# A change to a kernel

A Trainium2 kernel in Tile for eight cores. Each change is traced through the code before it is run; then its result is given, and at the end why.

## The inputs

From the reference program:

~~~python
kernel_name = 'mk_sandwich_d1_jaxref_r8_ac9704'
~~~

The reference program's inputs, by name, type and shape, before any split over the cores:

~~~text
L0_attn_x: bfloat16 [16, 512, 128]
L0_attn_Wq: bfloat16 [128, 512]
L0_attn_Wk: bfloat16 [128, 512]
L0_attn_Wv: bfloat16 [128, 512]
L0_attn_Wo: bfloat16 [512, 128]
L0_ffn_w1_w: bfloat16 [512, 128]
L0_ffn_w1_s: bfloat16 [512]
L0_ffn_w2_w: bfloat16 [512, 128]
L0_ffn_w2_s: bfloat16 [512]
L0_ffn_h1_w: bfloat16 [512, 512]
L0_ffn_h1_s: bfloat16 [512]
L0_ffn_h2_w: bfloat16 [512, 512]
L0_ffn_h2_s: bfloat16 [512]
L0_ffn_w3_w: bfloat16 [128, 512]
L0_ffn_w3_s: bfloat16 [128]
~~~

## The kernel

This version passes the check below.

~~~python
import numpy as np
import ml_dtypes
import concourse.bass as bass
import concourse.tile as tile
from concourse import mybir
BF = mybir.dt.bfloat16
F = mybir.dt.float32
AF = mybir.ActivationFunctionType
OP = mybir.AluOpType
GAMMA = 0.99
EPS = 1e-5
ACT_P = (
    (("As", 0), ("Ms", 0), ("A2", 0)),
    (("As", 0), ("Ms", 0), ("A2", 0), ("Ms", 1)),
)
NB = 2
T = 512
def input_shard_spec():
    return {"L0_attn_x": (("core_a", "core_b", "hbm"), None, None)}
def _tables():
    p = np.arange(128)
    j = np.arange(4)
    eps2 = EPS * GAMMA ** (-2.0 * (4 * p[:, None] + j[None, :]))
    ginv = GAMMA ** (-1.0 * (p[:, None] + 128 * j[None, :]))
    gt = np.broadcast_to(GAMMA ** np.arange(T)[None, :], (128, T))
    return np.ascontiguousarray(np.concatenate([eps2, ginv, gt], axis=1).astype(np.float32))
def kernel(tc, ins, outs):
    nc = tc.nc
    out = outs[0]
    x = ins["L0_attn_x"]
    tab_d = nc.inline_tensor(_tables(), name="ktab")
    from contextlib import ExitStack
    with ExitStack() as es:
        cp = es.enter_context(tc.sbuf_pool(name="const", bufs=1))
        wp = es.enter_context(tc.sbuf_pool(name="work", bufs=2))
        pp = es.enter_context(tc.psum_pool(name="pp", bufs=2))
        def sc_pair():
            return pp.tile([128, 1024], F, name="sc")
        def gn_bank(dt=F):
            return pp.tile([128, 512 if dt == F else 1024], dt, name="gn" if dt == F else "gnb", tag="gn", bufs=4)
        xn = cp.tile([128, NB, 4, 128], BF, name="xn")
        tab = cp.tile([128, 8 + T], F, name="tab")
        wqkv = cp.tile([128, 3, 512], BF, name="wqkv")
        Wo = cp.tile([128, 4, 128], BF, name="Wo")
        nc.sync.dma_start(out=xn[:, 0], in_=x[0].rearrange("(p j) d -> p j d", j=4))
        nc.scalar.dma_start(out=wqkv[:, 0], in_=ins["L0_attn_Wq"][:, :])
        nc.sync.dma_start(out=wqkv[:, 1], in_=ins["L0_attn_Wk"][:, :])
        nc.sync.dma_start(out=wqkv[:, 2], in_=ins["L0_attn_Wv"][:, :])
        nc.sync.dma_start(out=tab[:], in_=tab_d[:])
        nc.sync.dma_start(out=xn[:, 1], in_=x[1].rearrange("(p j) d -> p j d", j=4))
        raw = {}
        raw_h = cp.tile([128, 2, 4, 512], BF, name="raw_h", tag="every0")
        for n, ko, ki in (("w1", 4, 1), ("w2", 4, 1), ("h1", 4, 4), ("h2", 4, 4), ("w3", 1, 4)):
            w = raw_h[:, int(n[1]) - 1] if n in ("h1", "h2") else cp.tile([128, ko, ki * 128], BF, name="raw_" + n)[:]
            nc.sync.dma_start(out=w, in_=ins[f"L0_ffn_{n}_w"].rearrange("(k p) i -> p k i", p=128))
            sv = cp.tile([128, ko], BF, name="s_" + n)
            nc.sync.dma_start(out=sv[:], in_=ins[f"L0_ffn_{n}_s"].rearrange("(k p) -> p k", p=128))
            raw[n] = (w, sv, ko, ki)
        nc.sync.dma_start(out=Wo[:], in_=ins["L0_attn_Wo"].rearrange("(g p) d -> p g d", p=128))
        eps2 = tab[:, 0:4]
        ginv = tab[:, 4:8]
        gt = tab[:, 8:8 + T]
        eps1 = cp.tile([128, 4], F, name="eps1")
        nc.vector.memset(eps1[:], EPS)
        mhalf = cp.tile([128, 4], F, name="mhalf")
        nc.vector.memset(mhalf[:], -0.5)
        warm = cp.tile([128, 4], F, name="warm")
        nc.gpsimd.tensor_tensor(warm[:], eps1[:], mhalf[:], op=OP.pow)
        ident = cp.tile([128, 128], BF, name="ident")
        m_le = cp.tile([128, 128], BF, name="m_le")
        m_lt = cp.tile([128, 128], BF, name="m_lt")
        m_bd = cp.tile([128, 128], BF, name="m_bd")
        for m in (ident, m_le, m_lt, m_bd):
            nc.vector.memset(m[:], 1.0)
        tri = dict(pattern=[[1, 128]], fill=0.0, base=0, channel_multiplier=-1)
        nc.gpsimd.affine_select(ident[:], ident[:], compare_op=OP.is_equal, **tri)
        nc.gpsimd.affine_select(m_le[:], m_le[:], compare_op=OP.is_ge, **tri)
        nc.gpsimd.affine_select(m_lt[:], m_lt[:], compare_op=OP.is_gt, **tri)
        bd3 = m_bd[:].rearrange("p (b r) -> p b r", r=32)
        nc.gpsimd.affine_select(bd3, bd3, pattern=[[-32, 4], [0, 32]], compare_op=OP.is_ge, fill=0.0, base=0, channel_multiplier=1)
        nc.gpsimd.affine_select(bd3, bd3, pattern=[[32, 4], [0, 32]], compare_op=OP.is_ge, fill=0.0, base=31, channel_multiplier=-1)
        wT = {}
        def prep_scale(n, k0, k1):
            w, sv, ko, ki = raw[n]
            for k in range(k0, k1):
                if ki * ko > 4:
                    nc.vector.tensor_scalar(w[:, k], w[:, k], sv[:, k:k + 1], None, op0=OP.mult)
                else:
                    nc.gpsimd.tensor_tensor(w[:, k], w[:, k], sv[:, k:k + 1].broadcast_to([128, ki * 128]), op=OP.mult)
        def prep_tr(n, i0, per, eng):
            w, sv, ko, ki = raw[n]
            if n not in wT:
                wT[n] = cp.tile([128, ki, ko * 128], BF, name="T_" + n)
            ps = gn_bank(BF)
            for i in range(i0, i0 + per):
                for k in range(ko):
                    c = ((i - i0) * ko + k) * 128
                    nc.tensor.transpose(ps[:, c:c + 128], w[:, k, i * 128:(i + 1) * 128], ident[:])
            dst = wT[n][:, i0:i0 + per].rearrange("p a b -> p (a b)")
            if eng:
                nc.vector.tensor_copy(dst, ps[:, 0:512])
            else:
                nc.scalar.copy(dst, ps[:, 0:512])
        def all_prep():
            prep_scale("w1", 0, 4)
            prep_scale("w2", 0, 4)
            yield
            prep_tr("w1", 0, 1, 1)
            prep_scale("w3", 0, 1)
            yield
            prep_tr("w2", 0, 1, 0)
            prep_scale("h1", 0, 2)
            yield
            prep_tr("w3", 0, 4, 1)
            prep_scale("h1", 2, 4)
            yield
            for i in range(4):
                prep_tr("h1", i, 1, i % 2)
                prep_scale("h2", i, i + 1)
                yield
            for i in range(4):
                prep_tr("h2", i, 1, i % 2)
                yield
        def rstd_of(mv, eps_ap, name):
            r = wp.tile([128, 4], F, name=name)
            ea = eps1[:] if eps_ap is None else eps_ap
            nc.gpsimd.tensor_tensor(r[:], mv[:, :, 1], ea, op=OP.add)
            nc.gpsimd.tensor_tensor(r[:], r[:], mhalf[:], op=OP.pow)
            return r
        def stats(src4, name):
            st = wp.tile([128, 4, 6], F, name=name + "_st")
            mv = wp.tile([128, 4, 2], F, name=name + "_mv")
            for j in range(4):
                nc.vector.bn_stats(st[:, j], src4[:, j])
                nc.vector.bn_aggr(mv[:, j], st[:, j])
            return mv
        def norm_steps(src4, name, dst_view):
            mv = stats(src4, name)
            r = rstd_of(mv, None, name + "_r")
            yield
            xh = wp.tile([128, 4, 128], BF, name=name + "_xh")
            for j in range(4):
                nc.vector.tensor_scalar(xh[:, j], src4[:, j], mv[:, j, 0:1], r[:, j:j + 1], op0=OP.subtract, op1=OP.mult)
            ps = gn_bank(BF)
            for j in range(4):
                nc.tensor.transpose(ps[:, j * 128:(j + 1) * 128], xh[:, j], ident[:])
            yield
            nc.vector.tensor_copy(dst_view, ps[:, 0:512].rearrange("d (j p) -> d j p", j=4))
            yield
        class Unit:
            def __init__(self, b, g, xT, oT):
                self.b, self.g, self.xT, self.oT = b, g, xT, oT
                self.acts = ACT_P[(b * 4 + g) % len(ACT_P)]
            def pT(self):
                gc = slice(self.g * 128, (self.g + 1) * 128)
                out = []
                for w in range(2):
                    ps = gn_bank()
                    nc.tensor.matmul(ps[:], wqkv[:, w, gc], self.xT[:], start=True, stop=True)
                    t = wp.tile([128, T], BF, name="qkT"[w] + "T", bufs=3)
                    nc.scalar.copy(t[:], ps[:])
                    out.append(t)
                self.qT, self.kT = out
            def pN(self):
                gc = slice(self.g * 128, (self.g + 1) * 128)
                gb = ginv.unsqueeze(2).broadcast_to([128, 4, 128])
                out = []
                for w in (1, 2, 0):
                    ps = gn_bank()
                    for i in range(4):
                        nc.tensor.matmul(ps[:, i * 128:(i + 1) * 128], self.xT[:, i * 128:(i + 1) * 128], wqkv[:, w, gc], start=True, stop=True, skip_group_check=True)
                    t = wp.tile([128, 4, 128], BF, name="qkv"[w] + "n", bufs=3)
                    pv = ps[:].rearrange("p (i d) -> p i d", i=4)
                    if w == 2:
                        nc.vector.tensor_tensor(t[:], pv, gb, op=OP.mult)
                    else:
                        nc.scalar.copy(t[:], pv)
                    if w == 1:
                        self.kw = wp.tile([128, 4, 128], BF, name="kw", bufs=3)
                        nc.gpsimd.tensor_tensor(self.kw[:], t[:], gb, op=OP.mult)
                    out.append(t)
                self.kn, self.vn, self.qn = out
            def state(self, lh, rh, name):
                ps = gn_bank()
                for i in range(3):
                    for n in range(i, 3):
                        nc.tensor.matmul(ps[:, n * 128:(n + 1) * 128], lh[:, i], rh[:, i],
                                         start=(i == 0 and n == 0), stop=True, skip_group_check=True)
                t = wp.tile([128, 3, 128], BF, name=name)
                nc.vector.tensor_tensor(t[:], ps[:, 0:384].rearrange("p (n d) -> p n d", n=3),
                                        m_bd[:].unsqueeze(1).broadcast_to([128, 3, 128]), op=OP.mult)
                return t
            def scores(self, lT, rT, strict, nm, bufs):
                t = wp.tile([128, 4, 4, 128], BF, name=nm, bufs=bufs)
                for hp in range(2):
                    ps = sc_pair()
                    for i in range(4):
                        for h in (2 * hp, 2 * hp + 1):
                            c = (h % 2) * 512 + i * 128
                            nc.tensor.matmul(ps[:, c:c + 128],
                                             lT[32 * h:32 * h + 32, i * 128:(i + 1) * 128],
                                             rT[32 * h:32 * h + 32, i * 128:(i + 1) * 128],
                                             start=True, stop=True, skip_group_check=True)
                    bv = ps[:].rearrange("p (s t) -> p s t", t=128)
                    tv = t[:, 2 * hp:2 * hp + 2].rearrange("p h s t -> p (h s) t")
                    if (nm, hp) in self.acts:
                        nc.scalar.copy(tv, bv)
                        nc.gpsimd.affine_select(tv, tv, pattern=[[0, 8], [1, 128]],
                                                compare_op=OP.is_gt if strict else OP.is_ge,
                                                fill=0.0, base=0, channel_multiplier=-1)
                    else:
                        nc.vector.tensor_tensor(tv, bv, (m_lt if strict else m_le)[:].unsqueeze(1).broadcast_to([128, 8, 128]), op=OP.mult)
                return t
            def intra(self, bank, lh, mat):
                for i in range(4):
                    for h in range(4):
                        nc.tensor.matmul(bank[32 * h:32 * h + 32, i * 128:(i + 1) * 128], lh[:, i, h * 32:h * 32 + 32], mat[:, h, i],
                                         start=False, stop=True, skip_group_check=True)
            def inter(self, bank, S, R, first):
                for i in range(1, 4):
                    nc.tensor.matmul(bank[:, i * 128:(i + 1) * 128], S[:, i - 1], R[:, i * 128:(i + 1) * 128],
                                     start=(first and i == 1), stop=True, skip_group_check=True)
            def sA(self):
                self.As = self.scores(self.kT, self.qT, False, "As", 3)
            def sM(self):
                self.Ms = self.scores(self.qT, self.kT, True, "Ms", 2)
            def sA2(self):
                self.A2 = self.scores(self.qT, self.wT, False, "A2", 2)
            def sCS(self):
                self.Ss = self.state(self.kn, self.kw, "Ss")
                self.Cs = self.state(self.qn, self.vn, "Cs")
            def sG(self):
                self.Gs = self.state(self.kn, self.Yn, "Gs")
            def sw(self):
                wb = gn_bank()
                self.inter(wb, self.Ss, self.qT, True)
                self.intra(wb, self.kw, self.As)
                self.wT = wp.tile([128, T], BF, name="wT")
                nc.vector.tensor_tensor(self.wT[:], wb[:], gt, op=OP.mult)
            def sY(self):
                yb = gn_bank()
                for i in range(1, 4):
                    nc.tensor.matmul(yb[:, i * 128:(i + 1) * 128], self.kT[:, i * 128:(i + 1) * 128], self.Cs[:, i - 1],
                                     start=(i == 1), stop=True, skip_group_check=True)
                for i in range(4):
                    for h in range(4):
                        nc.tensor.matmul(yb[:, i * 128 + h * 32:i * 128 + h * 32 + 32], self.Ms[:, h, i], self.vn[:, i, h * 32:h * 32 + 32],
                                         start=False, stop=True, skip_group_check=True)
                self.Yn = wp.tile([128, 4, 128], BF, name="Yn")
                nc.scalar.mul(self.Yn[:].rearrange("p i d -> p (i d)"), yb[:], -1.0)
            def so(self):
                bank = gn_bank()
                self.inter(bank, self.Cs, self.wT, True)
                self.inter(bank, self.Gs, self.qT, False)
                self.intra(bank, self.Yn, self.As)
                self.intra(bank, self.vn, self.A2)
                nc.scalar.copy(self.oT[:, self.g], bank[:])
        def post_steps(b, oT, res):
            ps = gn_bank()
            for j in range(4):
                for g in range(4):
                    nc.tensor.matmul(ps[:, j * 128:(j + 1) * 128],
                                     oT[:, g].rearrange("p (t j) -> p j t", j=4)[:, j], Wo[:, g],
                                     start=(g == 0), stop=(g == 3))
            yield
            y4 = ps[:].rearrange("p (j d) -> p j d", j=4)
            mv = stats(y4, "ln2")
            r = rstd_of(mv, eps2, "ln2_r")
            yield
            yl = wp.tile([128, 4, 128], BF, name="yl")
            for j in range(4):
                nc.vector.tensor_scalar(yl[:, j], y4[:, j], mv[:, j, 0:1], r[:, j:j + 1], op0=OP.subtract, op1=OP.mult)
            x2 = wp.tile([128, 4, 128], F, name="x2")
            nc.vector.tensor_tensor(x2[:], yl[:], xn[:, b], op=OP.add)
            x2T = wp.tile([128, T], BF, name="x2T")
            yield
            yield from norm_steps(x2, "ln3", x2T[:].rearrange("d (j p) -> d j p", j=4))
            h0 = wp.tile([128, 4, T], BF, name="h0", bufs=1)
            for k in range(4):
                p1, p2 = gn_bank(), gn_bank()
                for nm, p in (("w1", p1), ("w2", p2)):
                    nc.tensor.matmul(p[:], wT[nm][:, 0, k * 128:(k + 1) * 128], x2T[:], start=True, stop=True)
                g = wp.tile([128, T], BF, name="silu")
                nc.scalar.activation(g[:], p1[:], AF.Silu)
                nc.vector.tensor_tensor(h0[:, k], p2[:], g[:], op=OP.mult)
                yield
            cur = h0
            for n in ("h1", "h2"):
                nx = wp.tile([128, 4, T], BF, name="act_" + n, bufs=1)
                for k in range(4):
                    p = gn_bank()
                    for i in range(4):
                        nc.tensor.matmul(p[:], wT[n][:, i, k * 128:(k + 1) * 128], cur[:, i], start=(i == 0), stop=(i == 3))
                    nc.scalar.activation(nx[:, k], p[:], AF.Gelu)
                    yield
                cur = nx
            ps = gn_bank()
            for j in range(4):
                for i in range(4):
                    nc.tensor.matmul(ps[:, j * 128:(j + 1) * 128], cur[:, i, j * 128:(j + 1) * 128], wT["w3"][:, i],
                                     start=(i == 0), stop=(i == 3))
            y4 = ps[:].rearrange("p (j d) -> p j d", j=4)
            mv = stats(y4, "ln4")
            r = rstd_of(mv, None, "ln4_r")
            yield
            yl = wp.tile([128, 4, 128], BF, name="yl4")
            for j in range(4):
                nc.vector.tensor_scalar(yl[:, j], y4[:, j], mv[:, j, 0:1], r[:, j:j + 1], op0=OP.subtract, op1=OP.mult)
            final = cp.tile([128, 4, 128], BF, name=f"final{b}")
            nc.vector.tensor_tensor(final[:], yl[:], x2[:], op=OP.add)
            res.append(final)
            yield
        every = [cp.tile([128, 8, 512], BF, name=f"every{b}", tag=f"every{b}") for b in range(NB)]
        def send(b, final):
            with tc.collective(replica_groups=[list(range(8))], shared_outs=[every[b][:]], sems=1) as cc:
                (recv,) = cc.sems
                cc.remote_dma_broadcast_einops(every[b][:], final[:].rearrange("p j d -> p (j d)"), remote_sem=recv, repeat="R p f -> S p R f")
                cc.wait_inc(recv, 16, acquire=[every[b][:]])
            ov = out.rearrange("(r b) (p j) d -> p r b (j d)", b=NB, j=4)
            for r in range(0, 8, 4):
                nc.sync.dma_start(out=ov[:, r:r + 4, b], in_=every[b][:, r:r + 4])
        xTs = [wp.tile([128, T], BF, name="xT") for _ in range(NB)]
        oTs = [wp.tile([128, 4, T], BF, name="oT") for _ in range(NB)]
        U = [Unit(b, g, xTs[b], oTs[b]) for b in range(NB) for g in range(4)]
        ln1 = [norm_steps(xn[:, b], "ln1", xTs[b][:].rearrange("d (p j) -> d j p", j=4)) for b in range(NB)]
        done = []
        prep = all_prep()
        post = post_steps(0, oTs[0], done)
        side = [None]
        per = (0, 2, 2, 2, 1, 1, 2, 2)
        def run_side(k):
            for _ in range(k):
                if side[0] is not None and next(side[0], "end") == "end":
                    side[0] = None
        ET = mybir.EngineType
        with tc.manual_schedule(engines={ET.PE, ET.Activation, ET.DVE, ET.Pool}):
            for _ in ln1[0]:
                pass
            U[0].pT()
            U[0].pN()
            next(ln1[1])
            U[0].sA()
            next(ln1[1])
            U[1].pT()
            U[0].sM()
            next(ln1[1])
            U[0].sCS()
            U[1].pN()
            for n in range(8):
                if n == 1:
                    side[0] = prep
                has1, has2 = n + 1 < 8, n + 2 < 8
                if has1:
                    U[n + 1].sA()
                U[n].sw()
                if n > 0:
                    U[n - 1].so()
                if n == 4:
                    side[0] = post
                run_side(per[n])
                if has1:
                    U[n + 1].sM()
                U[n].sY()
                if has1:
                    U[n + 1].sCS()
                run_side(per[n])
                U[n].sA2()
                if has2:
                    U[n + 2].pT()
                U[n].sG()
                if has2:
                    U[n + 2].pN()
                run_side(per[n])
            U[7].so()
            run_side(100)
        send(0, done[0])
        for _ in post_steps(1, oTs[1], done):
            pass
        send(1, done[1])
~~~

## The check

Each version is built for the chip and then run in the instruction-level simulator with its race detector on. The run must end, and the outputs must be finite and agree with the reference within bounds. A version can fail by a data race, a semaphore race, a deadlock, NaN or inf, wrong values, a read of memory that it has not written, or a refusal by the build. The simulator fills memory that was never written with NaN and refuses most reads of bytes that still belong to an earlier tile. Tile gives a tile its slot at its first write; tiles of one tag take their slots in the order in which the code first writes them, while other ready work may be reordered; a deadlock over slots is found when the kernel is built. The race detector takes semaphore waits and drains, with what follows from them, as order. Queue order serves between TensorE's matmuls and transposes, except in the row-tile case below; on another engine it does not order a compute instruction's write after an earlier compute instruction's read, whatever the distance. It also counts as data races, when nothing orders them, two engines on one PSUM bank and 32-partition quadrant, reads included; two matmuls from different row tiles of one tiling mode into one bank and quadrant; and two Pool instructions in which different Q7 cores both read or both write the same 16 partitions, the cores being counted from each operand's start partition. A wait on an engine's compute instruction covers its earlier compute instructions. Most reads of SBUF or PSUM bytes last written under another tensor's name are refused, padding included.

## Change 1, to the kernel above

~~~diff
--- before.py
+++ after.py
@@ -20,7 +20,7 @@
 def _tables():
     p = np.arange(128)
     j = np.arange(4)
-    eps2 = EPS * GAMMA ** (-2.0 * (4 * p[:, None] + j[None, :]))
+    eps2 = EPS * GAMMA ** (-2.0 * (2 * p[:, None] + 256 * (j // 2)[None, :] + (j % 2)[None, :]))
     ginv = GAMMA ** (-1.0 * (p[:, None] + 128 * j[None, :]))
     gt = np.broadcast_to(GAMMA ** np.arange(T)[None, :], (128, T))
     return np.ascontiguousarray(np.concatenate([eps2, ginv, gt], axis=1).astype(np.float32))
@@ -38,21 +38,21 @@
             return pp.tile([128, 1024], F, name="sc")
         def gn_bank(dt=F):
             return pp.tile([128, 512 if dt == F else 1024], dt, name="gn" if dt == F else "gnb", tag="gn", bufs=4)
-        xn = cp.tile([128, NB, 4, 128], BF, name="xn")
+        xn = cp.tile([128, NB, 2, 2, 128], BF, name="xn")
         tab = cp.tile([128, 8 + T], F, name="tab")
         wqkv = cp.tile([128, 3, 512], BF, name="wqkv")
         Wo = cp.tile([128, 4, 128], BF, name="Wo")
-        nc.sync.dma_start(out=xn[:, 0], in_=x[0].rearrange("(p j) d -> p j d", j=4))
+        xv = x.rearrange("b (h p j) d -> p b h j d", h=2, j=2)
+        nc.sync.dma_start(out=xn[:, 0], in_=xv[:, 0])
         nc.scalar.dma_start(out=wqkv[:, 0], in_=ins["L0_attn_Wq"][:, :])
         nc.sync.dma_start(out=wqkv[:, 1], in_=ins["L0_attn_Wk"][:, :])
         nc.sync.dma_start(out=wqkv[:, 2], in_=ins["L0_attn_Wv"][:, :])
         nc.sync.dma_start(out=tab[:], in_=tab_d[:])
-        nc.sync.dma_start(out=xn[:, 1], in_=x[1].rearrange("(p j) d -> p j d", j=4))
+        nc.sync.dma_start(out=xn[:, 1], in_=xv[:, 1])
         raw = {}
-        raw_h = cp.tile([128, 2, 4, 512], BF, name="raw_h", tag="every0")
         for n, ko, ki in (("w1", 4, 1), ("w2", 4, 1), ("h1", 4, 4), ("h2", 4, 4), ("w3", 1, 4)):
-            w = raw_h[:, int(n[1]) - 1] if n in ("h1", "h2") else cp.tile([128, ko, ki * 128], BF, name="raw_" + n)[:]
-            nc.sync.dma_start(out=w, in_=ins[f"L0_ffn_{n}_w"].rearrange("(k p) i -> p k i", p=128))
+            w = cp.tile([128, ko, ki * 128], BF, name="raw_" + n)
+            nc.sync.dma_start(out=w[:], in_=ins[f"L0_ffn_{n}_w"].rearrange("(k p) i -> p k i", p=128))
             sv = cp.tile([128, ko], BF, name="s_" + n)
             nc.sync.dma_start(out=sv[:], in_=ins[f"L0_ffn_{n}_s"].rearrange("(k p) -> p k", p=128))
             raw[n] = (w, sv, ko, ki)
@@ -66,6 +66,8 @@
         nc.vector.memset(mhalf[:], -0.5)
         warm = cp.tile([128, 4], F, name="warm")
         nc.gpsimd.tensor_tensor(warm[:], eps1[:], mhalf[:], op=OP.pow)
+        zero = cp.tile([128, 512], BF, name="zero")
+        nc.vector.memset(zero[:], 0.0)
         ident = cp.tile([128, 128], BF, name="ident")
         m_le = cp.tile([128, 128], BF, name="m_le")
         m_lt = cp.tile([128, 128], BF, name="m_lt")
@@ -73,12 +75,14 @@
         for m in (ident, m_le, m_lt, m_bd):
             nc.vector.memset(m[:], 1.0)
         tri = dict(pattern=[[1, 128]], fill=0.0, base=0, channel_multiplier=-1)
-        nc.gpsimd.affine_select(ident[:], ident[:], compare_op=OP.is_equal, **tri)
-        nc.gpsimd.affine_select(m_le[:], m_le[:], compare_op=OP.is_ge, **tri)
-        nc.gpsimd.affine_select(m_lt[:], m_lt[:], compare_op=OP.is_gt, **tri)
         bd3 = m_bd[:].rearrange("p (b r) -> p b r", r=32)
-        nc.gpsimd.affine_select(bd3, bd3, pattern=[[-32, 4], [0, 32]], compare_op=OP.is_ge, fill=0.0, base=0, channel_multiplier=1)
-        nc.gpsimd.affine_select(bd3, bd3, pattern=[[32, 4], [0, 32]], compare_op=OP.is_ge, fill=0.0, base=31, channel_multiplier=-1)
+        def build_ident():
+            nc.gpsimd.affine_select(ident[:], ident[:], compare_op=OP.is_equal, **tri)
+            nc.gpsimd.affine_select(m_le[:], m_le[:], compare_op=OP.is_ge, **tri)
+        def build_masks():
+            nc.gpsimd.affine_select(m_lt[:], m_lt[:], compare_op=OP.is_gt, **tri)
+            nc.gpsimd.affine_select(bd3, bd3, pattern=[[-32, 4], [0, 32]], compare_op=OP.is_ge, fill=0.0, base=0, channel_multiplier=1)
+            nc.gpsimd.affine_select(bd3, bd3, pattern=[[32, 4], [0, 32]], compare_op=OP.is_ge, fill=0.0, base=31, channel_multiplier=-1)
         wT = {}
         def prep_scale(n, k0, k1):
             w, sv, ko, ki = raw[n]
@@ -122,84 +126,104 @@
                 prep_tr("h2", i, 1, i % 2)
                 yield
         def rstd_of(mv, eps_ap, name):
-            r = wp.tile([128, 4], F, name=name)
-            ea = eps1[:] if eps_ap is None else eps_ap
-            nc.gpsimd.tensor_tensor(r[:], mv[:, :, 1], ea, op=OP.add)
-            nc.gpsimd.tensor_tensor(r[:], r[:], mhalf[:], op=OP.pow)
+            r = wp.tile([128, 2], F, name=name)
+            nc.gpsimd.tensor_tensor(r[:], mv[:, :, 1], eps_ap, op=OP.add)
+            nc.gpsimd.tensor_tensor(r[:], r[:], mhalf[:, 0:2], op=OP.pow)
             return r
-        def stats(src4, name):
-            st = wp.tile([128, 4, 6], F, name=name + "_st")
-            mv = wp.tile([128, 4, 2], F, name=name + "_mv")
-            for j in range(4):
-                nc.vector.bn_stats(st[:, j], src4[:, j])
+        def stats(src2, name):
+            st = wp.tile([128, 2, 6], F, name=name + "_st")
+            mv = wp.tile([128, 2, 2], F, name=name + "_mv")
+            for j in range(2):
+                nc.vector.bn_stats(st[:, j], src2[:, j])
+            for j in range(2):
                 nc.vector.bn_aggr(mv[:, j], st[:, j])
             return mv
-        def norm_steps(src4, name, dst_view):
-            mv = stats(src4, name)
-            r = rstd_of(mv, None, name + "_r")
-            yield
-            xh = wp.tile([128, 4, 128], BF, name=name + "_xh")
-            for j in range(4):
-                nc.vector.tensor_scalar(xh[:, j], src4[:, j], mv[:, j, 0:1], r[:, j:j + 1], op0=OP.subtract, op1=OP.mult)
+        def normed(dst, src2, mv, r):
+            for j in range(2):
+                nc.vector.tensor_scalar(dst[:, j], src2[:, j], mv[:, j, 0:1], r[:, j:j + 1], op0=OP.subtract, op1=OP.mult)
+        def norm_steps(src2, name, dst_view, gap):
+            mv = stats(src2, name)
+            r = rstd_of(mv, eps1[:, 0:2], name + "_r")
+            for _ in range(gap):
+                yield
+            xh = wp.tile([128, 2, 128], BF, name=name + "_xh")
+            normed(xh, src2, mv, r)
             ps = gn_bank(BF)
-            for j in range(4):
+            for j in range(2):
                 nc.tensor.transpose(ps[:, j * 128:(j + 1) * 128], xh[:, j], ident[:])
-            yield
-            nc.vector.tensor_copy(dst_view, ps[:, 0:512].rearrange("d (j p) -> d j p", j=4))
-            yield
+            if gap:
+                yield
+            nc.vector.tensor_copy(dst_view, ps[:, 0:256].rearrange("d (j p) -> d j p", j=2))
         class Unit:
-            def __init__(self, b, g, xT, oT):
-                self.b, self.g, self.xT, self.oT = b, g, xT, oT
-                self.acts = ACT_P[(b * 4 + g) % len(ACT_P)]
+            def __init__(self, idx, b, h, gp, xT, oT, prev):
+                self.b, self.h, self.gp, self.oT, self.prev = b, h, gp, oT, prev
+                self.xT = xT[:, 256 * h:256 * h + 256]
+                self.acts = ACT_P[idx % len(ACT_P)]
+                self.gc = [slice((2 * gp + gl) * 128, (2 * gp + gl + 1) * 128) for gl in range(2)]
             def pT(self):
-                gc = slice(self.g * 128, (self.g + 1) * 128)
                 out = []
                 for w in range(2):
                     ps = gn_bank()
-                    nc.tensor.matmul(ps[:], wqkv[:, w, gc], self.xT[:], start=True, stop=True)
-                    t = wp.tile([128, T], BF, name="qkT"[w] + "T", bufs=3)
+                    for gl in range(2):
+                        nc.tensor.matmul(ps[:, gl * 256:(gl + 1) * 256], wqkv[:, w, self.gc[gl]], self.xT, start=True, stop=True, skip_group_check=True)
+                    t = wp.tile([128, 512], BF, name="qk"[w] + "T", bufs=3)
                     nc.scalar.copy(t[:], ps[:])
                     out.append(t)
                 self.qT, self.kT = out
             def pN(self):
-                gc = slice(self.g * 128, (self.g + 1) * 128)
-                gb = ginv.unsqueeze(2).broadcast_to([128, 4, 128])
+                gb = ginv[:, 2 * self.h:2 * self.h + 2].unsqueeze(2).broadcast_to([128, 2, 256])
+                cols = slice(self.gp * 256, self.gp * 256 + 256)
                 out = []
                 for w in (1, 2, 0):
                     ps = gn_bank()
-                    for i in range(4):
-                        nc.tensor.matmul(ps[:, i * 128:(i + 1) * 128], self.xT[:, i * 128:(i + 1) * 128], wqkv[:, w, gc], start=True, stop=True, skip_group_check=True)
-                    t = wp.tile([128, 4, 128], BF, name="qkv"[w] + "n", bufs=3)
-                    pv = ps[:].rearrange("p (i d) -> p i d", i=4)
+                    for i in range(2):
+                        nc.tensor.matmul(ps[:, i * 256:(i + 1) * 256], self.xT[:, i * 128:(i + 1) * 128], wqkv[:, w, cols], start=True, stop=True, skip_group_check=True)
+                    t = wp.tile([128, 2, 256], BF, name="qkv"[w] + "n", bufs=5)
+                    pv = ps[:].rearrange("p (i d) -> p i d", i=2)
                     if w == 2:
                         nc.vector.tensor_tensor(t[:], pv, gb, op=OP.mult)
                     else:
                         nc.scalar.copy(t[:], pv)
                     if w == 1:
-                        self.kw = wp.tile([128, 4, 128], BF, name="kw", bufs=3)
+                        self.kw = wp.tile([128, 2, 256], BF, name="kw", bufs=5)
                         nc.gpsimd.tensor_tensor(self.kw[:], t[:], gb, op=OP.mult)
                     out.append(t)
                 self.kn, self.vn, self.qn = out
-            def state(self, lh, rh, name):
+            def state_mm(self, ps, src, names, i, first):
+                for z, (lh, rh) in enumerate(names):
+                    L, R = getattr(src, lh), getattr(src, rh)
+                    for gl in range(2):
+                        c = slice(gl * 128, (gl + 1) * 128)
+                        o = (2 * z + gl) * 128
+                        nc.tensor.matmul(ps[:, o:o + 128], L[:, i, c], R[:, i, c],
+                                         start=(first and z == 0 and gl == 0), stop=True, skip_group_check=True)
+            def state_evac(self, dst, ps, nz):
+                nc.vector.tensor_tensor(dst, ps[:, 0:nz * 256].rearrange("p (z d) -> p z d", d=128),
+                                        m_bd[:].unsqueeze(1).broadcast_to([128, 2 * nz, 128]), op=OP.mult)
+            def state_a(self, names, tag):
+                nz = len(names)
                 ps = gn_bank()
-                for i in range(3):
-                    for n in range(i, 3):
-                        nc.tensor.matmul(ps[:, n * 128:(n + 1) * 128], lh[:, i], rh[:, i],
-                                         start=(i == 0 and n == 0), stop=True, skip_group_check=True)
-                t = wp.tile([128, 3, 128], BF, name=name)
-                nc.vector.tensor_tensor(t[:], ps[:, 0:384].rearrange("p (n d) -> p n d", n=3),
-                                        m_bd[:].unsqueeze(1).broadcast_to([128, 3, 128]), op=OP.mult)
+                t = wp.tile([128, 2, 2 * nz, 128], BF, name=tag)
+                if self.h == 1:
+                    for i in range(2):
+                        self.state_mm(ps, self.prev, names, i, i == 0)
+                    self.state_evac(t[:, 0], ps, nz)
+                return ps, t, names
+            def state_b(self, part):
+                ps, t, names = part
+                self.state_mm(ps, self, names, 0, self.h == 0)
+                self.state_evac(t[:, 1], ps, len(names))
                 return t
             def scores(self, lT, rT, strict, nm, bufs):
                 t = wp.tile([128, 4, 4, 128], BF, name=nm, bufs=bufs)
                 for hp in range(2):
                     ps = sc_pair()
-                    for i in range(4):
+                    for s in range(4):
                         for h in (2 * hp, 2 * hp + 1):
-                            c = (h % 2) * 512 + i * 128
+                            c = (h % 2) * 512 + s * 128
                             nc.tensor.matmul(ps[:, c:c + 128],
-                                             lT[32 * h:32 * h + 32, i * 128:(i + 1) * 128],
-                                             rT[32 * h:32 * h + 32, i * 128:(i + 1) * 128],
+                                             lT[32 * h:32 * h + 32, s * 128:(s + 1) * 128],
+                                             rT[32 * h:32 * h + 32, s * 128:(s + 1) * 128],
                                              start=True, stop=True, skip_group_check=True)
                     bv = ps[:].rearrange("p (s t) -> p s t", t=128)
                     tv = t[:, 2 * hp:2 * hp + 2].rearrange("p h s t -> p (h s) t")
@@ -212,168 +236,210 @@
                         nc.vector.tensor_tensor(tv, bv, (m_lt if strict else m_le)[:].unsqueeze(1).broadcast_to([128, 8, 128]), op=OP.mult)
                 return t
             def intra(self, bank, lh, mat):
-                for i in range(4):
+                for s in range(4):
+                    gl, il = s // 2, s % 2
                     for h in range(4):
-                        nc.tensor.matmul(bank[32 * h:32 * h + 32, i * 128:(i + 1) * 128], lh[:, i, h * 32:h * 32 + 32], mat[:, h, i],
+                        c0 = gl * 128 + h * 32
+                        nc.tensor.matmul(bank[32 * h:32 * h + 32, s * 128:(s + 1) * 128], lh[:, il, c0:c0 + 32], mat[:, h, s],
                                          start=False, stop=True, skip_group_check=True)
+            def inter_slots(self):
+                return [(gl, il, slice((2 * gl + il) * 128, (2 * gl + il + 1) * 128)) for il in ((1,) if self.h == 0 else (0, 1)) for gl in range(2)]
             def inter(self, bank, S, R, first):
-                for i in range(1, 4):
-                    nc.tensor.matmul(bank[:, i * 128:(i + 1) * 128], S[:, i - 1], R[:, i * 128:(i + 1) * 128],
-                                     start=(first and i == 1), stop=True, skip_group_check=True)
+                for n, (gl, il, c) in enumerate(self.inter_slots()):
+                    nc.tensor.matmul(bank[:, c], S[:, il, gl], R[:, c], start=(first and n == 0), stop=True, skip_group_check=True)
             def sA(self):
                 self.As = self.scores(self.kT, self.qT, False, "As", 3)
             def sM(self):
                 self.Ms = self.scores(self.qT, self.kT, True, "Ms", 2)
             def sA2(self):
                 self.A2 = self.scores(self.qT, self.wT, False, "A2", 2)
-            def sCS(self):
-                self.Ss = self.state(self.kn, self.kw, "Ss")
-                self.Cs = self.state(self.qn, self.vn, "Cs")
-            def sG(self):
-                self.Gs = self.state(self.kn, self.Yn, "Gs")
-            def sw(self):
-                wb = gn_bank()
-                self.inter(wb, self.Ss, self.qT, True)
-                self.intra(wb, self.kw, self.As)
-                self.wT = wp.tile([128, T], BF, name="wT")
-                nc.vector.tensor_tensor(self.wT[:], wb[:], gt, op=OP.mult)
+            def cs_a(self):
+                self.pCS = self.state_a((("kn", "kw"), ("qn", "vn")), "CS")
+            def cs_b(self):
+                t = self.state_b(self.pCS)
+                self.Ss, self.Cs = t[:, :, 0:2], t[:, :, 2:4]
+            def g_a(self):
+                self.pG = self.state_a((("kn", "Yn"),), "Gs")
+            def g_b(self):
+                self.Gs = self.state_b(self.pG)
+            def w_inter(self):
+                self.wb = gn_bank()
+                self.inter(self.wb, self.Ss, self.qT, True)
+            def w_intra(self):
+                self.intra(self.wb, self.kw, self.As)
+                self.wT = wp.tile([128, 512], BF, name="wT")
+                nc.vector.tensor_tensor(self.wT[:].rearrange("p (g t) -> p g t", g=2), self.wb[:].rearrange("p (g t) -> p g t", g=2),
+                                        gt[:, self.h * 256:self.h * 256 + 256].unsqueeze(1).broadcast_to([128, 2, 256]), op=OP.mult)
             def sY(self):
                 yb = gn_bank()
-                for i in range(1, 4):
-                    nc.tensor.matmul(yb[:, i * 128:(i + 1) * 128], self.kT[:, i * 128:(i + 1) * 128], self.Cs[:, i - 1],
-                                     start=(i == 1), stop=True, skip_group_check=True)
-                for i in range(4):
+                for n, (gl, il, c) in enumerate(self.inter_slots()):
+                    nc.tensor.matmul(yb[:, (il * 2 + gl) * 128:(il * 2 + gl + 1) * 128], self.kT[:, c], self.Cs[:, il, gl],
+                                     start=(n == 0), stop=True, skip_group_check=True)
+                for s in range(4):
+                    gl, il = s // 2, s % 2
                     for h in range(4):
-                        nc.tensor.matmul(yb[:, i * 128 + h * 32:i * 128 + h * 32 + 32], self.Ms[:, h, i], self.vn[:, i, h * 32:h * 32 + 32],
+                        c0 = gl * 128 + h * 32
+                        nc.tensor.matmul(yb[:, il * 256 + c0:il * 256 + c0 + 32], self.Ms[:, h, s], self.vn[:, il, c0:c0 + 32],
                                          start=False, stop=True, skip_group_check=True)
-                self.Yn = wp.tile([128, 4, 128], BF, name="Yn")
+                self.Yn = wp.tile([128, 2, 256], BF, name="Yn", bufs=5)
                 nc.scalar.mul(self.Yn[:].rearrange("p i d -> p (i d)"), yb[:], -1.0)
-            def so(self):
-                bank = gn_bank()
-                self.inter(bank, self.Cs, self.wT, True)
-                self.inter(bank, self.Gs, self.qT, False)
-                self.intra(bank, self.Yn, self.As)
-                self.intra(bank, self.vn, self.A2)
-                nc.scalar.copy(self.oT[:, self.g], bank[:])
-        def post_steps(b, oT, res):
+            def o_inter(self):
+                self.ob = gn_bank()
+                self.inter(self.ob, self.Cs, self.wT, True)
+                self.inter(self.ob, self.Gs, self.qT, False)
+            def o_intra(self):
+                self.intra(self.ob, self.Yn, self.As)
+                self.intra(self.ob, self.vn, self.A2)
+                nc.scalar.copy(self.oT[:, 2 * self.gp:2 * self.gp + 2].rearrange("p g t -> p (g t)"), self.ob[:])
+        def post_steps(b, h, oT, send, gap):
             ps = gn_bank()
-            for j in range(4):
+            for j in range(2):
                 for g in range(4):
                     nc.tensor.matmul(ps[:, j * 128:(j + 1) * 128],
-                                     oT[:, g].rearrange("p (t j) -> p j t", j=4)[:, j], Wo[:, g],
+                                     oT[:, g].rearrange("p (t j) -> p j t", j=2)[:, j], Wo[:, g],
                                      start=(g == 0), stop=(g == 3))
-            yield
-            y4 = ps[:].rearrange("p (j d) -> p j d", j=4)
-            mv = stats(y4, "ln2")
-            r = rstd_of(mv, eps2, "ln2_r")
-            yield
-            yl = wp.tile([128, 4, 128], BF, name="yl")
-            for j in range(4):
-                nc.vector.tensor_scalar(yl[:, j], y4[:, j], mv[:, j, 0:1], r[:, j:j + 1], op0=OP.subtract, op1=OP.mult)
-            x2 = wp.tile([128, 4, 128], F, name="x2")
-            nc.vector.tensor_tensor(x2[:], yl[:], xn[:, b], op=OP.add)
-            x2T = wp.tile([128, T], BF, name="x2T")
-            yield
-            yield from norm_steps(x2, "ln3", x2T[:].rearrange("d (j p) -> d j p", j=4))
-            h0 = wp.tile([128, 4, T], BF, name="h0", bufs=1)
-            for k in range(4):
+            y2 = wp.tile([128, 2, 128], F, name="y2")
+            nc.scalar.copy(y2[:].rearrange("p j d -> p (j d)"), ps[:, 0:256])
+            yield
+            mv = stats(y2, "ln2")
+            r = rstd_of(mv, eps2[:, 2 * h:2 * h + 2], "ln2_r")
+            for _ in range(gap):
+                yield
+            yl = wp.tile([128, 2, 128], BF, name="yl")
+            normed(yl, y2, mv, r)
+            x2 = wp.tile([128, 2, 128], F, name="x2", bufs=3)
+            nc.vector.tensor_tensor(x2[:], yl[:], xn[:, b, h], op=OP.add)
+            x2T = wp.tile([128, 256], BF, name="x2T")
+            yield
+            yield from norm_steps(x2, "ln3", x2T[:].rearrange("d (j p) -> d j p", j=2), gap)
+            yield
+            h0 = wp.tile([128, 4, 256], BF, name="h0")
+            flat = lambda ap: ap.rearrange("p a t -> p (a t)")
+            for k2 in range(2):
                 p1, p2 = gn_bank(), gn_bank()
                 for nm, p in (("w1", p1), ("w2", p2)):
-                    nc.tensor.matmul(p[:], wT[nm][:, 0, k * 128:(k + 1) * 128], x2T[:], start=True, stop=True)
-                g = wp.tile([128, T], BF, name="silu")
+                    for kk in range(2):
+                        k = 2 * k2 + kk
+                        nc.tensor.matmul(p[:, kk * 256:(kk + 1) * 256], wT[nm][:, 0, k * 128:(k + 1) * 128], x2T[:], start=True, stop=True, skip_group_check=True)
+                g = wp.tile([128, 512], BF, name="silu")
                 nc.scalar.activation(g[:], p1[:], AF.Silu)
-                nc.vector.tensor_tensor(h0[:, k], p2[:], g[:], op=OP.mult)
+                nc.vector.tensor_tensor(flat(h0[:, 2 * k2:2 * k2 + 2]), p2[:], g[:], op=OP.mult)
                 yield
             cur = h0
             for n in ("h1", "h2"):
-                nx = wp.tile([128, 4, T], BF, name="act_" + n, bufs=1)
-                for k in range(4):
+                nx = wp.tile([128, 4, 256], BF, name="act_" + n)
+                for k2 in range(2):
                     p = gn_bank()
-                    for i in range(4):
-                        nc.tensor.matmul(p[:], wT[n][:, i, k * 128:(k + 1) * 128], cur[:, i], start=(i == 0), stop=(i == 3))
-                    nc.scalar.activation(nx[:, k], p[:], AF.Gelu)
+                    for kk in range(2):
+                        k = 2 * k2 + kk
+                        for i in range(4):
+                            nc.tensor.matmul(p[:, kk * 256:(kk + 1) * 256], wT[n][:, i, k * 128:(k + 1) * 128], cur[:, i], start=(i == 0), stop=(i == 3), skip_group_check=True)
+                    nc.scalar.activation(flat(nx[:, 2 * k2:2 * k2 + 2]), p[:], AF.Gelu)
                     yield
                 cur = nx
             ps = gn_bank()
-            for j in range(4):
+            for j in range(2):
                 for i in range(4):
                     nc.tensor.matmul(ps[:, j * 128:(j + 1) * 128], cur[:, i, j * 128:(j + 1) * 128], wT["w3"][:, i],
                                      start=(i == 0), stop=(i == 3))
-            y4 = ps[:].rearrange("p (j d) -> p j d", j=4)
-            mv = stats(y4, "ln4")
-            r = rstd_of(mv, None, "ln4_r")
-            yield
-            yl = wp.tile([128, 4, 128], BF, name="yl4")
-            for j in range(4):
-                nc.vector.tensor_scalar(yl[:, j], y4[:, j], mv[:, j, 0:1], r[:, j:j + 1], op0=OP.subtract, op1=OP.mult)
-            final = cp.tile([128, 4, 128], BF, name=f"final{b}")
+            y2 = wp.tile([128, 2, 128], F, name="y2")
+            nc.scalar.copy(y2[:].rearrange("p j d -> p (j d)"), ps[:, 0:256])
+            yield
+            mv = stats(y2, "ln4")
+            r = rstd_of(mv, eps1[:, 0:2], "ln4_r")
+            for _ in range(gap):
+                yield
+            yl = wp.tile([128, 2, 128], BF, name="yl4")
+            normed(yl, y2, mv, r)
+            final = cp.tile([128, 2, 128], BF, name=f"final{b}{h}")
             nc.vector.tensor_tensor(final[:], yl[:], x2[:], op=OP.add)
-            res.append(final)
-            yield
-        every = [cp.tile([128, 8, 512], BF, name=f"every{b}", tag=f"every{b}") for b in range(NB)]
-        def send(b, final):
-            with tc.collective(replica_groups=[list(range(8))], shared_outs=[every[b][:]], sems=1) as cc:
-                (recv,) = cc.sems
-                cc.remote_dma_broadcast_einops(every[b][:], final[:].rearrange("p j d -> p (j d)"), remote_sem=recv, repeat="R p f -> S p R f")
-                cc.wait_inc(recv, 16, acquire=[every[b][:]])
-            ov = out.rearrange("(r b) (p j) d -> p r b (j d)", b=NB, j=4)
+            for _ in range(gap):
+                yield
+            send(2 * b + h, final)
+        every = [cp.tile([128, 8, 256], BF, name=f"every{k}") for k in range(4)]
+        ov = out.rearrange("(r b) (h p j) d -> p b h r (j d)", b=NB, h=2, j=2)
+        def send(k, final):
+            cc.remote_dma_broadcast_einops(every[k][:], final[:].rearrange("p j d -> p (j d)"), remote_sem=cc.sems[k], repeat="R p f -> S p R f")
+        def store(k):
+            cc.wait_inc(cc.sems[k], 16, acquire=[every[k][:]])
             for r in range(0, 8, 4):
-                nc.sync.dma_start(out=ov[:, r:r + 4, b], in_=every[b][:, r:r + 4])
+                nc.sync.dma_start(out=ov[:, k // 2, k % 2, r:r + 4], in_=every[k][:, r:r + 4])
         xTs = [wp.tile([128, T], BF, name="xT") for _ in range(NB)]
-        oTs = [wp.tile([128, 4, T], BF, name="oT") for _ in range(NB)]
-        U = [Unit(b, g, xTs[b], oTs[b]) for b in range(NB) for g in range(4)]
-        ln1 = [norm_steps(xn[:, b], "ln1", xTs[b][:].rearrange("d (p j) -> d j p", j=4)) for b in range(NB)]
-        done = []
-        prep = all_prep()
-        post = post_steps(0, oTs[0], done)
-        side = [None]
-        per = (0, 2, 2, 2, 1, 1, 2, 2)
-        def run_side(k):
+        oTs = [wp.tile([128, 4, 256], BF, name="oT", bufs=4) for _ in range(4)]
+        U = []
+        for idx in range(8):
+            b, h, gp = idx // 4, (idx // 2) % 2, idx % 2
+            U.append(Unit(idx, b, h, gp, xTs[b], oTs[2 * b + h], U[idx - 2] if h else None))
+        def ln1(b, h, gap):
+            return norm_steps(xn[:, b, h], "ln1", xTs[b][:, 256 * h:256 * h + 256].rearrange("d (p j) -> d j p", j=2), gap)
+        lanes = []
+        def point(k=1):
             for _ in range(k):
-                if side[0] is not None and next(side[0], "end") == "end":
-                    side[0] = None
+                for ln in list(lanes):
+                    if next(ln, "end") == "end":
+                        lanes.remove(ln)
+        def ln1_rest():
+            for b, h in ((0, 1), (1, 0), (1, 1)):
+                yield from ln1(b, h, 2)
+                yield
         ET = mybir.EngineType
-        with tc.manual_schedule(engines={ET.PE, ET.Activation, ET.DVE, ET.Pool}):
-            for _ in ln1[0]:
-                pass
-            U[0].pT()
-            U[0].pN()
-            next(ln1[1])
-            U[0].sA()
-            next(ln1[1])
-            U[1].pT()
-            U[0].sM()
-            next(ln1[1])
-            U[0].sCS()
-            U[1].pN()
-            for n in range(8):
-                if n == 1:
-                    side[0] = prep
-                has1, has2 = n + 1 < 8, n + 2 < 8
-                if has1:
-                    U[n + 1].sA()
-                U[n].sw()
-                if n > 0:
-                    U[n - 1].so()
-                if n == 4:
-                    side[0] = post
-                run_side(per[n])
-                if has1:
-                    U[n + 1].sM()
-                U[n].sY()
-                if has1:
-                    U[n + 1].sCS()
-                run_side(per[n])
-                U[n].sA2()
-                if has2:
-                    U[n + 2].pT()
-                U[n].sG()
-                if has2:
-                    U[n + 2].pN()
-                run_side(per[n])
-            U[7].so()
-            run_side(100)
-        send(0, done[0])
-        for _ in post_steps(1, oTs[1], done):
-            pass
-        send(1, done[1])
+        with tc.collective(replica_groups=[list(range(8))], shared_outs=[e[:] for e in every], sems=4) as cc:
+            with tc.manual_schedule(engines={ET.PE, ET.Activation, ET.DVE, ET.Pool}):
+                build_ident()
+                wm = gn_bank()
+                for _ in range(12):
+                    nc.tensor.matmul(wm[:], zero[:, 0:128], zero[:], start=True, stop=True)
+                for _ in ln1(0, 0, 0):
+                    pass
+                build_masks()
+                U[0].pT()
+                U[0].pN()
+                U[1].pT()
+                U[0].sA()
+                U[1].pN()
+                U[0].sM()
+                U[0].cs_a()
+                U[0].cs_b()
+                lanes.append(ln1_rest())
+                point(2)
+                for n in range(8):
+                    if n == 0:
+                        lanes.append(all_prep())
+                    if n in (2, 4, 6):
+                        lanes.append(post_steps((n - 2) // 4, (n // 2 - 1) % 2, oTs[n // 2 - 1], send, 2))
+                    has1, has2 = n + 1 < 8, n + 2 < 8
+                    if has1:
+                        U[n + 1].sA()
+                    U[n].w_inter()
+                    if n > 0:
+                        U[n - 1].o_inter()
+                    U[n].w_intra()
+                    point()
+                    if n > 0:
+                        U[n - 1].o_intra()
+                    point()
+                    if has1:
+                        U[n + 1].sM()
+                    U[n].sY()
+                    if has1:
+                        U[n + 1].cs_a()
+                    point()
+                    if has1:
+                        U[n + 1].cs_b()
+                    point()
+                    U[n].g_a()
+                    U[n].sA2()
+                    if has2:
+                        U[n + 2].pT()
+                    U[n].g_b()
+                    point()
+                    if has2:
+                        U[n + 2].pN()
+                    point()
+                U[7].o_inter()
+                U[7].o_intra()
+                lanes.append(post_steps(1, 1, oTs[3], send, 1))
+                while lanes:
+                    point()
+                for k in range(4):
+                    store(k)
~~~

### Trace

1. The diff, hunk by hunk.
 - `_tables`: new formula for `eps2`; still 4 columns.
 - `xn` becomes `[128, NB, 2, 2, 128]`, loaded through `xv`. `raw_h`, which shared tag `every0`, is removed; h1 and h2 get their own raw tiles.
 - New `zero` tile, and the mask building is split into `build_ident` and `build_masks`.
 - `rstd_of`, `stats`, `normed` and `norm_steps` work on two row groups, with a `gap` of yields.
 - `Unit` covers half a sequence and two head groups. `kn`, `vn`, `qn`, `kw` and `Yn` get `bufs=5`. State is split into `state_a` and `state_b`, using `prev`.
 - `intra`, `inter`, `sY`, `w_*` and `o_*` get new slot indices. `oT` becomes `[128, 4, 256]`.
 - `post_steps` handles one half of one batch. `every` becomes four tiles, under one collective with four semaphores.
 - The driver keeps a list `lanes`, advanced by `point()`.

2. Layout of the halves. Row 256h + 2p + j goes to partition p, and `eps2` uses 2p + 256·(j//2) + j%2, so columns 2h and 2h+1 carry that row. `rearrange("d (p j) -> d j p", j=2)` returns columns to sequence order. In `post_steps`, `"p (t j) -> p j t"` selects rows 2t+j. These agree.

3. PSUM bits in `inter` and `intra`. For h=0 the slots are il=1 with gl=0,1, so columns 128:256 and 384:512. The first matmul writes 128 partitions with `start=True`, and the Trainium skill's PSUM page says such a matmul clears the whole bank on every quadrant it writes. Does column 0:128 then add onto stale data? Each `intra` write there lands in its own quadrant h, finds a clear bit and overwrites. The second `intra` of `o_intra` adds. In `sY` the 32-column pieces are disjoint, so il=0 overwrites as well.

4. State. For h=0, `state_a` writes nothing and `state_b` starts the group and fills `t[:, 1]`; `inter_slots` then reads only il=1, so `t[:, 0]` stays unread. For h=1, `state_a` adds two chunks of `prev` and evacuates `t[:, 0]`, then `state_b` adds self chunk 0. This is a causal prefix, and Tile orders the second matmuls after the VectorE read of that tile.

5. Slots of `bufs=5`. `U[3].g_a` at n=3 reads `U[1].kn`. `U[4].pN` runs at n=2, and `U[5].pN` runs at n=3 after that `g_a`. Units 1 to 5 make five tiles, and the sixth write (unit 6) comes at n=4. It fits.

6. Does the `gn` tag with 4 slots lock up? In one trip `wb` and `ob` are open together, and `wb` is read out in `w_intra` before the first `point()`. A norm bank is held over one `point()` interval. With `ob` and a norm bank held, the SwiGLU step's `p1` and `p2` bring the count to four, and these two are read in the same step. `g_a` for h=1 holds one bank while `pT` passes two through. No point traced needs a fifth bank before a held one can be read.

7. When is `xT` ready? The lane `ln1_rest` gets `point(2)` before the loop. For (0,1) its steps are: stats, idle, transposes, copy into `xT`. The fourth advance is the second point of n=0, and `U[2].pT` follows the fourth point of n=0, so that half is written first. For (1,0) the copy is advance 8, and `U[4].pT` at n=2 follows advance 12, where the lane's last copy is made. Those reads are covered.

8. When is `oT` ready for `post_steps`? At n=2 the top of the trip runs `lanes.append(post_steps((n - 2) // 4, (n // 2 - 1) % 2, oTs[n // 2 - 1], send, 2))`, that is b=0, h=0, `oTs[0]`. Its writers are unit 0 (gp=0, groups 0:2) and unit 1 (gp=1, groups 2:4), through `nc.scalar.copy(self.oT[:, 2 * self.gp:2 * self.gp + 2]...)` in `o_intra`.
 - Unit 0's `o_intra` runs at n=1. Unit 1's runs at n=2, as `U[n - 1].o_intra()`.
 - The order in trip 2 is: `U[3].sA`, `U[2].w_inter`, `U[1].o_inter`, `U[2].w_intra`, `point()`, then `U[1].o_intra()`.

9. Does that first `point()` really reach the matmuls? `point` calls `next(ln, "end")` on every lane, the newly appended one included. The body of `post_steps` has no yield before its first work: `ps = gn_bank()`, then for j=0,1 and g=0..3 a matmul on `oT[:, g]...[:, j]` with `Wo[:, g]`, then the `y2` copy, then `yield`. So g=2 and g=3 are read in trip 2 before unit 1's copy has been issued.

10. Could a wait or reordering repair it? Tile tracks accesses as the code issues them, so a later write is an overwrite to be held behind the read; it supplies no data to it. The block is also under `manual_schedule` for PE and Activation. The copy of unit 1 therefore waits for the matmuls, and there is no cycle, because the matmuls need nothing from it. This is not an unordered race either.

11. What is in those bytes? `oT` has `bufs=4` and exactly four tiles, so `oTs[0]` reuses no earlier tile of its tag. Unit 0 wrote columns 0:512 of the 1024 per partition; columns 512:1024 have had no writer. They still hold the simulator's NaN fill. The same happens at n=4 (`oTs[1]`, unit 3) and at n=6 (`oTs[2]`, unit 5). Only the last lane, appended after `U[7].o_intra()`, reads a finished tile.

12. Remaining places. The `all_prep` lane runs beside `ln1_rest` and advances 12 times in trips 0 and 1, so `wT` for w1 and w2 exists long before the post lane's SwiGLU. `build_masks` precedes `sM` and `cs_b`, the first users of `m_lt` and `m_bd`; `m_le` is built in `build_ident`, before `sA`. The warm-up matmuls read only `zero`, which a memset fills. Each `every[k]` has its own semaphore and a wait for 16. GpSimd gets only SBUF operands in the new lines. The collective's internals are not printed.

13. Weighing. The early read of `oTs[0][:, 2:4]` in trip 2 happens on every schedule, well before any send. Its bytes are unwritten, so the failure to expect is a read of never-written memory. No build refusal or slot cycle was found to come earlier.

Verdict before the run: it reads memory that it has not written, or goes out of bounds (chance of passing: 3 in 100).

### Result

The version read memory that it had not written, or went out of bounds.

~~~text
concourse.bass_interp.WorkerFailure: Worker process crashed during simulation: 1 (exit code 1), 2 (exit code 1), 3 (exit code 1), 4 (exit code 1), 5 (exit code 1), 6 (exit code 1), 7 (exit code 1), 8 (exit code 1)
Worker 1 raised RuntimeError: Attempt to read data for sbuf tensor oT_156 (id: 34) accessed memory that's uninitialized
(The other workers' errors are in this exception's `raised`, and on stderr.)
~~~

## Trying a fix

Steps 8 to 11 found this fault. The message's oT_156 is likely `oTs[0]`, whose groups 2 and 3 are read before unit 1 fills them. The lane must first be advanced after `U[n - 1].o_intra()`; appending it there mends trips 2, 4 and 6 together.

~~~diff
--- before.py
+++ after.py
@@ -406,6 +406,4 @@
                     if n == 0:
                         lanes.append(all_prep())
-                    if n in (2, 4, 6):
-                        lanes.append(post_steps((n - 2) // 4, (n // 2 - 1) % 2, oTs[n // 2 - 1], send, 2))
                     has1, has2 = n + 1 < 8, n + 2 < 8
                     if has1:
@@ -418,4 +416,6 @@
                     if n > 0:
                         U[n - 1].o_intra()
+                    if n in (2, 4, 6):
+                        lanes.append(post_steps((n - 2) // 4, (n // 2 - 1) % 2, oTs[n // 2 - 1], send, 2))
                     point()
                     if has1:
~~~

Every writer of the half's `oT` tile now precedes the lane's first matmul. Each of these lanes starts one point later. A lane takes 20 advances and lanes start 12 apart, so at most two overlap; their `x2`, `y2` and `gn` banks still fit. The remaining risk is a second fault that the early read hid, above all in the single collective with four semaphores, whose internals are not printed. Chance of passing: 85 in 100.

The patched version passed the check.

The run bears out the cause; the patched version was not run on a chip. The patch cures the fault, adds no order beyond the one needed, and gives up only one `point()` of head start for three lanes. "A lane takes 20 advances and lanes start 12 apart" is false for the last lane: with gap 1 it takes 16 and starts 11 after the third. At most two still overlap. No other place needs mending.

## Why change 1 failed

The rule comes from the check: a matmul's read of SBUF bytes with no earlier writer is refused. The parent kernel set `side[0] = post` after `U[n - 1].so()` and before `run_side`, which protected the same read. In the failing order Tile only holds the late copy behind the read, so by the code a chip would also multiply whatever those bytes held, and nothing in the code checks them (not run).

The trace in hindsight. The forecast of the trace was right, by the right cause: steps 8 and 9 decided it, and step 11 placed the missing columns correctly.

Step 5's "the sixth write (unit 6) comes at n=4" holds only when the count starts at unit 1. From unit 0, the sixth write of each five-slot tag of `pN` is unit 5's, at n=3; it takes unit 0's slot, whose last reader over those tags is `U[2].g_a`, of `kn`, at n=2. The slots still suffice.

Step 6's "With `ob` and a norm bank held" never meets the SwiGLU step. In the failing version the n=2 lane makes `p1` and `p2` in its advances 9 and 10, points 3 and 4 of trip 3, where `ob` is already evacuated; the n=4 and n=6 lanes keep the same offsets, and the last lane starts after `U[7].o_intra()`. In the patched version these advances come one point later.

The passing run settles the doubts over slots, state and `xT`, which the repair leaves in place, and over the single collective for this check.

To carry over. When a generator lane is appended to an interleaved schedule, find the point at which each of its advances falls, the first one above all, and check that every producer of what that advance reads comes earlier in the order in which the code issues its instructions, including the last partial writer of a shared tile.
